# A change to a kernel

A Trainium2 kernel in raw Bass. Each change is traced through the code before it is run; then its result is given, and at the end why.

## The inputs

From the reference program:

~~~python
kernel_name = 'mk_decoder_postln_d1_seqx_r8_d9b96c'
~~~

The reference program's inputs, by name, type and shape:

~~~text
x: float32 [1, 1024, 128]
ctx_1024: float32 [1, 6404, 128]
L0_attn_U: float32 [128, 32]
L0_xattn_Wq: float32 [128, 128]
L0_xattn_bq: float32 [128]
L0_xattn_Wk: float32 [128, 128]
L0_xattn_bk: float32 [128]
L0_xattn_Wv: float32 [128, 128]
L0_xattn_bv: float32 [128]
L0_xattn_Wo: float32 [128, 128]
L0_xattn_bo: float32 [128]
L0_ffn_clip_x: float32 [1]
L0_ffn_clip_down: float32 [1]
L0_ffn_w_gate: float32 [352, 128]
L0_ffn_w_up: float32 [352, 128]
L0_ffn_w_down: float32 [128, 352]
~~~

## The kernel

This version passes the check below. Parts that the changes do not touch are left out, as marked.

~~~python
import math
from contextlib import ExitStack
import concourse.bass as bass
from concourse import mybir
F32 = mybir.dt.float32
BF16 = mybir.dt.bfloat16
I32 = mybir.dt.int32
ALU = mybir.AluOpType
ACT = mybir.ActivationFunctionType
AX = mybir.AxisListType
P = 128
D = 128
R = 32
T = 1024
TQ = T // P
HQ = 512
S = 6404
NT = -(-S // P)
LAST = S - (NT - 1) * P
CT = 3
NC = NT // CT
CK = CT * P
H = 16
DH = D // H
G = 4
NG = H // G
R2 = 2
G2 = G // R2
KR = 59
W2 = P // R2
K_LOAD = 16 * 3 * R2
Q_LOAD = 16 * 4 * R2
BU = 3
KS = 4
BPC = CT * G // BU
NP = 8
VPC = 4
AHEAD = 5
V_AHEAD = 2 * VPC
DVE_ROWS = 5
PHASES = NG * (T // HQ)
LAST_UNITS = (CT - 1) * G + 1
LAST_BPC = LAST_UNITS // BU
BPP = (NC - 1) * BPC + LAST_BPC
BLOCKS = PHASES * BPP
I = 352
IT = -(-I // P)
ISPANS = [(P, 0, 2), (I - 2 * P, 2, 3)]
EPS = 1e-5
QMAX = 127.0
ROUND = 1.5 * 2.0 ** 23
SCORE_LIMIT = 60.0
SCALE = float(DH) ** -0.5
LOG2E = math.log2(math.e)
QSCALE = SCALE * LOG2E
EW = 512
EH = EW // 2
E_BLOCK = BPC - 2
E_UNITS = NC - 2
EXP2_LEAD = 0x3aae0400
EXP2 = [753.2197875976562, 522.0919799804688, 180.93934631347656,
        41.8090705871582, 7.287810325622559]
E_MIN = -116.0
E_STEPS = 12
E_TAKEN = 4
assert NT == NC * CT and 2 * BPC == NP and NC % KS == 1 and NG % KS == 0 and LAST <= P // G
assert LAST_UNITS % BU == 0 and LAST_BPC == 3 and BLOCKS % NP == 0
def decoder_layer(nc, x, ctx_in, U, Wq, bq, Wk, bk, Wv, bv, Wo, bo, clip_x, clip_down,
                  w_gate, w_up, w_down, out, score_limit=SCORE_LIMIT):
    stack = ExitStack()
    with stack:
        def sb(name, shape, dt=F32):
            return stack.enter_context(nc.sbuf_tensor(name, shape, dt))
        def sem(name):
            return stack.enter_context(nc.semaphore(name))
        k_parts_dram = nc.dram_tensor("k_parts_dram", [NC, 3, P, CK], BF16, kind="Internal")
        q_parts_dram = nc.dram_tensor("q_parts_dram", [2, 3, P, HQ], BF16, kind="Internal")
        shift_dram = nc.dram_tensor("shift_dram", [2, NG, 3, G, HQ], BF16, kind="Internal")
        ps = stack.enter_context(nc.psum_tensor("ps", [P, 8, 512], F32))
        ACC = [6, 7]
# ... lines 81 to 122 left out
        bias_turned = sb("bias_turned", [2, D])
        k_parts = sb("k_parts", [P, 4, 3, CK], BF16)
        q_parts = sb("q_parts", [P, 2, 3, HQ], BF16)
        qf = sb("qf", [P, 2, HQ])
        qr = sb("qr", [P, 2, HQ])
        k_abs = sb("k_abs", [P, NC])
        q_abs = sb("q_abs", [P, 2])
        kq_max = sb("kq_max", [P, 3])
# ... lines 131 to 135 left out
        v_op = sb("v_op", [P, 2, CT, G * (DH + 1)])
        probs = sb("probs", [P, NP, BU, 512])
        e_t = sb("e_t", [P, EW])
        e_f = sb("e_f", [P, EW])
        e_u = sb("e_u", [P, EW])
        e_pow = sb("e_pow", [P, EW], I32)
        acc_sb = sb("acc_sb", [P, HQ])
        acc_t = sb("acc_t", [P, HQ // R, R])
        att_rden = sb("att_rden", [P, HQ // R])
        att_rows = sb("att_rows", [P, HQ])
# ... lines 146 to 166 left out
        act_s = sb("act_s", [P, 8])
        gu_s = sb("gu_s", [P, 2, IT])
        xq_t = sb("xq_t", [P, T], BF16)
        probs_flat = probs.rearrange("p n u t -> p (n u t)")
        attn_e = probs_flat[:, (NP * BU * 512 - TQ * T):].rearrange("p (j t) -> p j t", j=TQ)
        kr = probs[:, 0].rearrange("p u t -> p (u t)").rearrange("p (k t) -> p k t", k=4)
        hq = k_parts.rearrange("p a b c -> p (a b c)")[:, 0:IT * T].rearrange("p (i t) -> p i t", i=IT)
# ... lines 174 to 193 left out
        k_loaded = [sem(f"k_loaded{i}") for i in range(KS)]
        q_loaded = [sem("q_loaded0"), sem("q_loaded1")]
        v_staged = sem("v_staged")
        scores_done, probs_ready, values_done = sem("scores_done"), sem("probs_ready"), sem("values_done")
        acc_step, e_step, e_probs = sem("acc_step"), sem("e_step"), sem("e_probs")
        e_pow_ready = sem("e_pow_ready")
        att_ready, o_written = sem("att_ready"), sem("o_written")
        g_k_loaded, g_q_loaded = sem("g_k_loaded"), sem("g_q_loaded")
        g_scores_done, g_max_taken = sem("g_scores_done"), sem("g_max_taken")
# ... lines 203 to 205 left out
        class Chain:
            def __init__(self, engine, semaphore):
                self.engine, self.semaphore, self.count = engine, semaphore, 0
            def step(self, instruction):
                self.count += 1
                instruction.then_inc(self.semaphore, 1)
                self.engine.wait_ge(self.semaphore, self.count)
        x_rows = x.rearrange("a (p j) d -> (a p) j d", j=TQ)
        out_rows = out.rearrange("a (p j) d -> (a p) j d", j=TQ)
        ctx_flat = ctx_in.rearrange("a s d -> (a s) d")
        ctx_rows = ctx_flat[0:(NT - 1) * P, :].rearrange("(p j) d -> p j d", j=NT - 1)
        def row_bc(ap):
            v = ap.rearrange("(a n) -> a n", a=1)
            return bass.AP(v.tensor, v.offset, [[0, P], [1, ap.shape[0]]])
        def e_count(ph, c):
            return ph * E_UNITS + max(c - 1, 0) + 1
        def e_low(ap):
            return ap.bitcast(mybir.dt.int16).rearrange("p (t w) -> p t w", w=2)[:, :, 0]
        block = stack.enter_context(nc.Block())
        def load_k(sp, slot, chunk, group, signal, counter=None, count=None):
            src = k_parts_dram[chunk, 0, group, :]
            rows = P // (NG * R2)
            starts = [[sp.snap(src.offset + n * (P * CK) + r * (rows * CK)) for r in range(R2)]
                      for n in range(3)]
            if counter is not None:
                sp.wait_ge(counter, count)
            for r in range(R2):
                for part, (a, copies) in enumerate(((0, 3), (24, 3), (48, 1))):
                    sp.dma_start(k_op[W2 * r + a:W2 * r + a + DH * copies, slot, :, :
                                      ].rearrange("p i t -> p (i t)"),
                                 bass.AP(src.tensor, starts[part][r],
                                         [[G2 * CK, DH], [0, copies], [1, G2 * CK]])
                                 ).then_inc(signal, 16)
        def load_q(sp, slot, half, group_rows, group, signal, counter=None, count=None):
            src = q_parts_dram[half, 0, group_rows, :]
            rows = P // (NG * R2)
# ... lines 242 to 314 left out
            def load_ctx(c0, k):
                sp.dma_start(ctx_nat[:, k % 4], ctx_rows[:, bass.ds((c0 + k) * CT, CT), :]
                             ).then_inc(ctx_loaded[k % 4], 16)
            def store_k(c0, k):
                sp.wait_ge(k_parts_ready, c0 + (k + 1))
                sp.dma_start(k_parts_dram[c0 + k].rearrange("a p t -> p a t"), k_parts[:, k % 4]
                             ).then_inc(k_parts_written[k % 4], 16)
# ... lines 322 to 374 left out
            def all_written():
                for slot in range(4):
                    sp.wait_ge(k_parts_written[slot], 16 * len(range(slot, NC, 4)))
# ... lines 378 to 389 left out
                def load(slot, before, chunk, group):
                    load_k(sp, slot, chunk, slice(32 * group, 32 * group + 32), k_loaded[slot],
                           scores_done, before + AHEAD)
# ... lines 393 to 413 left out
        def _(pool):
# ... lines 415 to 435 left out
            def third_part(c0, k):
                pool.wait_ge(k_mid_ready, c0 + (k + 1))
                pool.tensor_tensor(k_parts[:, k % 4, 2, :], kr[:, k % 4, :], k_parts[:, k % 4, 1, :],
                                   ALU.subtract).then_inc(k_parts_ready, 1)
# ... lines 440 to 462 left out
            pool.tensor_tensor(
                x1_bo[:], x1[:],
                bass.AP(bo_bc[:].tensor, bo_bc[:].offset, [list(bo_bc[:].ap[0]), [0, TQ], [1, D]]),
                ALU.add).then_inc(x1_bo_ready, 1)
            def stage(slot, m, tile, head):
                pool.wait_ge(v_ready, NC + 1)
                pool.wait_ge(values_done, m * VPC + VPC)
                pool.tensor_copy(
                    v_op[:, slot].rearrange("p j (h d) -> p j h d", h=G),
                    v_all[:, bass.ds(tile, CT), head:head + G, :]).then_inc(v_staged, 1)
            def powers(ph, c):
                pool.wait_ge(e_step, E_STEPS * (e_count(ph, c) - 1) + 2)
                pool.tensor_scalar(e_pow[:], e_low(e_t[:]), float(2 ** 23), float(EXP2_LEAD),
                                   ALU.mult, ALU.add).then_inc(e_pow_ready, 1)
            for ph in range(PHASES):
                for c in range(NC):
                    m = ph * NC + c
                    stage(m % 2, m, c * CT, ph % NG * G)
                    if c != 1 and c < NC - 1:
                        powers(ph, c)
        @block.scalar
        def _(act):
            chain = Chain(act, act_step)
# ... lines 486 to 493 left out
            act.activation(y_sq[:], y_rhs[0:R, :], ACT.Square).then_inc(act_setup, 1)
            def turn_ctx(c0, k, first):
                act.wait_ge(ctx_turned, c0 + (k + 1))
                if not (first and k < 2):
                    act.wait_ge(v_projected, c0 + (k - 1))
                act.activation(ctx_t[:, k % 2, :], ps[:, k % 2, 0:CK], ACT.Copy).then_inc(ctx_t_ready, 1)
            def whole(c0, k, first):
                act.wait_ge(k_projected, c0 + (k + 1))
                if not (first and k < 2):
                    act.wait_ge(k_r_ready, c0 + (k - 1))
                act.activation(kf[:, k % 2, :], ps[:, 2 + k % 2, 0:CK], ACT.Identity,
                               bias=bias_cols[:, 0:1]).then_inc(kf_ready, 1)
            def first_part(c0, k, first):
                if not first:
                    act.wait_ge(k_parts_written[k % 4], c0 * 4 + 16 * (k // 4))
                act.wait_ge(kf_ready, c0 + (k + 1))
                act.activation(k_parts[:, k % 4, 0, :], kf[:, k % 2, :], ACT.Copy
                               ).then_inc(k_hi_ready, 1)
            def second_part(c0, k):
                act.wait_ge(k_r_ready, c0 + (k + 1))
                act.activation(k_parts[:, k % 4, 1, :], kr[:, k % 4, :], ACT.Copy
                               ).then_inc(k_mid_ready, 1)
            def prepare(c0, k, first, fresh):
                if not fresh or k >= 1:
                    if first and k == 1:
                        act.wait_ge(dve_setup, V_BIAS)
                    whole(c0, k - 1, first)
                turn_ctx(c0, k, first)
                if not fresh or k >= 1:
                    first_part(c0, k - 1, first)
                if not fresh or k >= 2:
                    second_part(c0, k - 2)
# ... lines 526 to 549 left out
            for half in range(2):
                act.wait_ge(pe_setup, SETUP_Q + half)
                chain.step(act.activation(qf[:, half, :], ps[:, 6 + half, :], ACT.Identity,
                                          bias=bias_cols[:, 1:2], scale=QSCALE))
                act.activation(q_parts[:, half, 0, :], qf[:, half, :], ACT.Copy).then_inc(act_setup, 1)
            with act.Fori(2, NC // 4) as r:
                for k in range(4):
# ... lines 557 to 563 left out
            act.wait_ge(k_parts_ready, NC)
            def exponentials(b, count, columns=BU * 512):
                act.wait_ge(scores_done, count)
                bank = BU * (b % 2)
                act.activation(probs[:, b % NP].rearrange("p u t -> p (u t)")[:, 0:columns],
                               ps[:, bank:bank + BU, :].rearrange("p u t -> p (u t)")[:, 0:columns],
                               ACT.Exp, scale=1.0 / LOG2E).then_inc(probs_ready, 1)
            def shared(s):
                return BU * 512 - EW if s == E_BLOCK else BU * 512
            for ph in range(PHASES):
                f = ph * BPP
                for s in range(BPC):
                    exponentials(f + s, f + (s + 1 + AHEAD), shared(s))
                for s in range(BPC, 2 * BPC):
                    exponentials(f + s, f + (s + 1 + AHEAD))
                with act.Fori(0, E_UNITS // 2) as r:
                    for s in range(2 * BPC, 4 * BPC):
                        exponentials(f + s, r * (2 * BPC) + (f + s + 1 + AHEAD), shared(s % BPC))
                for s in range((NC - 1) * BPC, BPP):
                    exponentials(f + s, f + (s + 1 + AHEAD))
            act.wait_ge(pe_tail, TAIL_ATT_T)
            act.activation(o_t[32 * (NG - 1):P, HQ:T], ps[32 * (NG - 1):P, 1, :], ACT.Copy
                           ).then_inc(act_tail, 1)
            act.preload_act_table(ACT.Sqrt)
            def norm(signal, target):
                act.wait_ge(dve_tail, signal)
                for j in range(DVE_ROWS, TQ):
                    last = act.activation(target[:, j, :], res[:, j, :], ACT.Identity,
                                          scale=rstd[:, j:j + 1], bias=shift[:, j:j + 1])
                return last
# ... lines 594 to 617 left out
        def spread(dve, js):
            for j in js:
                last = dve.bn_stats(stats[:, j, :], res[:, j, :])
            return last
        def moments(dve):
            for j in range(TQ):
                last = dve.bn_aggr(mean_var[:, j, :], stats[:, j, :])
            return last
        def normalise(dve, target, js):
            for j in js:
                last = dve.tensor_scalar(target[:, j, :], res[:, j, :], mean_var[:, j, 0:1],
                                         rstd[:, j:j + 1], ALU.subtract, ALU.mult)
            return last
        @block.vector
        def _(dve):
# ... lines 633 to 672 left out
            def ffn_weights():
                dve.wait_ge(ffn_w_loaded, FFN_LOADS)
                for rows, a, b in ISPANS:
                    dve.tensor_reduce(w_gu_max[0:rows, :, a:b], w_gu[0:rows, :, a:b, :], AX.X, ALU.max,
                                      apply_absolute_value=True)
                chain.step(dve.tensor_reduce(w_dn_s[:, 0:1], w_dn[:], AX.X, ALU.max,
                                             apply_absolute_value=True))
                for rows, a, b in ISPANS:
                    dve.tensor_scalar(w_gu_scale[0:rows, :, a:b], w_gu_max[0:rows, :, a:b], 1.0 / QMAX,
                                      None, ALU.mult)
                chain.step(dve.tensor_scalar(w_dn_s[:, 1:2], w_dn_s[:, 0:1], 1.0 / QMAX, None, ALU.mult))
                for rows, a, b in ISPANS:
                    dve.reciprocal(w_gu_inv[0:rows, :, a:b], w_gu_scale[0:rows, :, a:b])
                chain.step(dve.reciprocal(w_dn_s[:, 2:3], w_dn_s[:, 1:2]))
                each = [(w_gu[0:rows, n, i, :], w_gu_inv[0:rows, n, i:i + 1], w_gu_q[0:rows, n, i, :])
                        for rows, a, b in ISPANS for i in range(a, b) for n in range(2)]
                each.append((w_dn[:], w_dn_s[:, 2:3], w_dn_q[:]))
                for w, inv, _ in each:
                    last = dve.tensor_scalar(w, w, inv, QMAX, ALU.mult, ALU.min)
                chain.step(last)
                for w, _, _ in each:
                    last = dve.tensor_scalar(w, w, -QMAX - 1.0, ROUND, ALU.max, ALU.add)
                chain.step(last)
                for w, _, q in each:
                    last = dve.tensor_scalar(q, w, ROUND, None, ALU.subtract)
                dve.tensor_scalar(dn_diag[:], ident[:], w_dn_s[:, 1:2], None, ALU.mult)
                chain.step(last)
            ffn_weights()
            chain.step(dve.memset(gmax[:], 0.0))
            dve.wait_ge(attn_e_ready, TQ)
            chain.step(dve.reciprocal(attn_rden[:], attn_den[:]))
            dve.wait_ge(pe_setup, SETUP_OT)
            for j in range(TQ):
# ... lines 706 to 735 left out
            def largest():
                dve.wait_ge(k_abs_ready, NC)
                dve.tensor_reduce(kq_max[:, 0:1], k_abs[:], AX.X, ALU.max)
                chain.step(dve.tensor_reduce(kq_max[:, 1:2], q_abs[:], AX.X, ALU.max))
                dve.tensor_tensor(kq_max[:, 2:3], kq_max[:, 0:1], kq_max[:, 1:2], ALU.mult
                                  ).then_inc(dve_setup, 1)
# ... lines 742 to 753 left out
            dve.tensor_tensor(v_all[:, NT - 1].rearrange("p (g k) d -> p g k d", k=G),
                              v_all[:, NT - 1].rearrange("p (g k) d -> p g k d", k=G),
                              bass.AP(last_rows[:].tensor, last_rows[:].offset,
                                      [list(last_rows[:].ap[0]), [0, NG], [1, G], [0, DH + 1]]),
                              ALU.mult).then_inc(v_ready, 1)
            def add_acc(ph):
                dve.wait_ge(values_done, V_AHEAD + VPC * NC * (ph + 1))
                acc_chain.step(dve.tensor_copy(acc_sb[:], ps[:, ACC[0], :]))
                acc_chain.step(dve.tensor_tensor(acc_sb[:], acc_sb[:], ps[:, ACC[1], :], ALU.add))
            acc_chain = Chain(dve, acc_step)
            halves = (slice(0, EH), slice(EH, EW))
            def take(ph, c):
                block = ph * BPP + c * BPC + E_BLOCK
                bank = BU * (block % 2) + BU - 1
                done = E_STEPS * (e_count(ph, c) - 1)
                dve.wait_ge(scores_done, block + 1 + AHEAD)
                for cols in halves:
                    score = ps[:, bank, 512 - EW + cols.start:512 - EW + cols.stop]
                    dve.tensor_scalar(e_t[:, cols], score, E_MIN, ROUND, ALU.max, ALU.add
                                      ).then_inc(e_step, 1)
                for n, cols in enumerate(halves):
                    score = ps[:, bank, 512 - EW + cols.start:512 - EW + cols.stop]
                    dve.wait_ge(e_step, done + n + 1)
                    dve.scalar_tensor_tensor(out=e_f[:, cols], in0=score, scalar=E_MIN,
                                             in1=e_low(e_t[:, cols]), op0=ALU.max, op1=ALU.subtract
                                             ).then_inc(e_step, 1)
            def power(ph, c):
                block = ph * BPP + c * BPC + E_BLOCK
                done = E_STEPS * (e_count(ph, c) - 1)
                for i, a in enumerate(reversed(EXP2[1:])):
                    u = e_f if i == 0 else e_u
                    for n, cols in enumerate(halves):
                        dve.wait_ge(e_step, done + 2 + 2 * i + n + 1)
                        dve.scalar_tensor_tensor(out=e_u[:, cols], in0=u[:, cols], scalar=a,
                                                 in1=e_f[:, cols], op0=ALU.add, op1=ALU.mult
                                                 ).then_inc(e_step, 1)
                for n, cols in enumerate(halves):
                    dve.wait_ge(e_step, done + E_STEPS - 2 + n + 1)
                    dve.wait_ge(e_pow_ready, e_count(ph, c))
                    dve.scalar_tensor_tensor(
                        out=probs[:, block % NP, BU - 1, 512 - EW + cols.start:512 - EW + cols.stop],
                        in0=e_u[:, cols], scalar=EXP2[0], in1=e_pow[:, cols].bitcast(F32),
                        op0=ALU.add, op1=ALU.mult).then_inc(e_probs, 1)
            def turn_acc():
                acc_chain.step(dve.transpose(acc_t[:].rearrange("p n d -> p (n d)"), acc_sb[:]))
                acc_chain.step(dve.reciprocal(att_rden[:], acc_t[:, :, DH]))
                acc_chain.step(dve.tensor_tensor(
                    acc_t[:, :, 0:DH], acc_t[:, :, 0:DH],
                    bass.AP(att_rden[:].tensor, att_rden[:].offset,
                            [list(att_rden[:].ap[0]), [1, HQ // R], [0, DH]]), ALU.mult))
            for ph in range(PHASES):
                take(ph, 0)
                if ph:
                    add_acc(ph - 1)
                power(ph, 0)
                if ph:
                    turn_acc()
                    if ph > 1:
                        dve.wait_ge(o_written, 16 * G * (ph - 1))
                    dve.transpose(att_rows[:], acc_t[:].rearrange("p n d -> p (n d)")).then_inc(att_ready, 1)
                for c in range(2, NC - 1):
                    take(ph, c)
                    power(ph, c)
            dve.wait_ge(x1_bo_ready, 1)
            for b in range(2):
                dve.wait_ge(pe_tail, TAIL_WO[b])
# ... lines 820 to 846 left out
            def norm(std, target):
                dve.wait_ge(act_tail, std)
                chain.step(dve.reciprocal(rstd[:], rstd[:]))
                dve.scalar_tensor_tensor(out=shift[:], in0=mean_var[:, :, 0], scalar=-1.0, in1=rstd[:],
                                         op0=ALU.mult, op1=ALU.mult).then_inc(dve_tail, 1)
                normalise(dve, target, range(DVE_ROWS)).then_inc(dve_tail, 1)
# ... lines 853 to 855 left out
            def global_scale(column, signal):
                dve.wait_ge(pe_tail, signal)
                dve.tensor_reduce(gmax_row[:, column:column + 1], ps[0:1, 2, 0:P], AX.X, ALU.max
                                  ).then_inc(dve_tail, 1)
                dve.wait_ge(pe_tail, signal + 1)
                chain.step(dve.tensor_scalar(act_s[:, 2 * column:2 * column + 1], ps[:, 2, P:P + 1],
                                             sig[:, column:column + 1], None, ALU.mult))
                dve.reciprocal(act_s[:, 2 * column + 1:2 * column + 2],
                               act_s[:, 2 * column:2 * column + 1]).then_inc(dve_tail, 1)
# ... lines 865 to 917 left out
        def _(pe):
# ... lines 919 to 931 left out
            def turn(c0, k, first):
                pe.wait_ge(ctx_loaded[k % 4], c0 * 4 + 16)
                if not (first and k < 2):
                    pe.wait_ge(ctx_t_ready, c0 + (k - 1))
                for j in range(CT):
                    last = pe.transpose(ps[:, k % 2, P * j:P * j + P], ctx_nat[:, k % 4, j, :], ident[:])
                last.then_inc(ctx_turned, 1)
            def project(c0, k, first):
                pe.wait_ge(ctx_t_ready, c0 + (k + 1))
                if not (first and k < 2):
                    pe.wait_ge(kf_ready, c0 + (k - 1))
                    pe.wait_ge(v_ready, c0 + (k - 1))
                pe.matmul(ps[:, 2 + k % 2, 0:CK], wk_turned[:], ctx_t[:, k % 2, :],
                          start=True, stop=True).then_inc(k_projected, 1)
                for j in range(CT):
                    last = pe.matmul(ps[:, 4 + k % 2, P * j:P * j + P],
                                     ctx_t[:, k % 2, P * j:P * j + P], wv_sb[:], start=True, stop=True)
                last.then_inc(v_projected, 1)
            def prepare(c0, k):
                turn(c0, k, False)
                project(c0, k - 1, False)
# ... lines 953 to 971 left out
            def attend(j):
                pe.wait_ge(attn_e_ready, j + 1)
                for b in range(2):
                    last = pe.matmul(ps[:, 4 + b, :], x_nat[:, j, :], attn_e[:, j, HQ * b:HQ * b + HQ],
                                     start=(j == 0), stop=(j == TQ - 1), skip_group_check=True)
                if j == TQ - 1:
                    last.then_inc(attn_o_done, 1)
# ... lines 979 to 1034 left out
            def score(kslot, q, bank, j, k, a):
                i, r = divmod(k, R2)
                return pe.matmul(ps[a:a + P // G, bank, :],
                                 k_op[W2 * r:W2 * r + KR, kslot, i, P * j + a:P * j + a + P // G],
                                 q_op[W2 * r:W2 * r + KR, q, i, :], start=True, stop=True,
                                 skip_group_check=True)
            def scores(kslot, q, ph, last_chunk, s):
                banks = [BU * ((ph * BPP + s) % 2) + u for u in range(BU)]
                packed = last_chunk and s == LAST_BPC - 1
                if packed:
                    for k in range(0, G, R2):
                        score(kslot, q, banks[BU - 1], CT - 1, k, P // G * k)
                for u in range(BU - packed):
                    j, k = divmod(s * BU + u, G)
                    for a in range(0, P, P // G):
                        last = score(kslot, q, banks[u], j, k, a)
                if packed:
                    for k in range(1, G, R2):
                        last = score(kslot, q, banks[BU - 1], CT - 1, k, P // G * k)
                last.then_inc(scores_done, 1)
            def values(slot, first_block, j, last_chunk, count=1, first=False, a=0, b=HQ):
                packed = last_chunk and j == CT - 1
                for k in range(G):
                    block, u = divmod(j * G + (0 if packed else k), BU)
                    for h in range(R2):
                        if packed and h != k // G2:
                            continue
                        last = pe.matmul(ps[32 * k:32 * k + DH + 1, ACC[h], a:b],
                                         v_op[W2 * h:W2 * h + W2, slot, j, (DH + 1) * k:(DH + 1) * (k + 1)],
                                         probs[W2 * h:W2 * h + W2, (first_block + block) % NP, u, a:b],
                                         start=first, stop=True, skip_group_check=True)
                last.then_inc(values_done, count)
            def chunk(ph, c, i=None, reach=0):
                m = ph * NC + c
                q = ph % 2
                f = ph * BPP + c * BPC
                def at(count, step):
                    return count if i is None else pe.to_reg(i * (reach * step) + count)
                def wait(signal, count):
                    if i is not None:
                        pe.wait_ge(consts_ready, 1)
                    pe.wait_ge(signal, count)
                for s in range(LAST_BPC if c == NC - 1 else BPC):
                    if s == 0 and c:
                        wait(e_step, at(E_STEPS * (e_count(ph, c - 1) - 1) + E_TAKEN,
                                        E_STEPS))
                    wait(probs_ready, at(f + s + 1, BPC))
                    scores(m % KS, q, ph, c == NC - 1, s)
                    if s == 2 and m + 1 < PHASES * NC:
                        wait(k_loaded[(m + 1) % KS], at(K_LOAD * ((m + 1) // KS + 1), K_LOAD // KS))
                    if m == 0:
                        continue
                    slot = 1 - m % 2
                    if s == 0:
                        wait(v_staged, at(m, 1))
                    if c == 0:
                        if s < CT:
                            values(slot, f - LAST_BPC, s, True, count=2 if s == 1 else 1)
                    elif c == NC - 1:
                        if s == 2:
                            pe.wait_ge(e_probs, 2 * e_count(ph, c - 1))
                        values(slot, f - BPC, s, False, count=2 if s == 1 else 1)
                    elif s == 0:
                        if c == 1 and ph:
                            pe.wait_ge(acc_step, ACC_STEPS * (ph - 1) + 2)
                        values(slot, f - BPC, 0, False, first=c == 1)
                    elif s == 3:
                        wait(e_probs, at(2 * e_count(ph, c - 1), 2))
                        values(slot, f - BPC, 2, False)
                    else:
                        values(slot, f - BPC, 1, False, a=(s - 1) * (HQ // 2), b=s * (HQ // 2))
            pe.wait_ge(k_loaded[0], K_LOAD)
            for ph in range(PHASES):
                pe.wait_ge(q_loaded[ph % 2], Q_LOAD * (ph // 2 + 1))
                chunk(ph, 0)
                chunk(ph, 1)
                with pe.Fori(0, (NC - 5) // KS) as i:
                    for c in range(2, 2 + KS):
                        chunk(ph, c, i, KS)
                for c in range(NC - 3, NC):
                    chunk(ph, c)
            def project_out(half):
                for st in range(4):
                    j = 4 * half + st
                    last = pe.matmul(ps[:, WO_BANKS[half], P * st:P * st + P],
                                     o_t[:, P * j:P * j + P], wo_sb[:], start=True, stop=True)
                last.then_inc(pe_tail, 1)
            pe.wait_ge(o_written, 16 * G * NG)
            pe.wait_ge(probs_ready, BLOCKS + 1)
            project_out(0)
            pe.wait_ge(v_staged, PHASES * NC)
            for j in range(CT):
                pe.wait_ge(probs_ready, BLOCKS + min(j + 1, 2))
                values((PHASES * NC - 1) % 2, BLOCKS - LAST_BPC, j, True, count=2 if j == 1 else 1)
            pe.wait_ge(acc_step, LAST_ACC)
            for j in range(4):
                last = pe.transpose(ps[:, 0, P * j:P * j + P], acc_sb[:, P * j:P * j + P], ident[:])
# ... lines 1132 to 1158 left out
            def spread_max(column, at, first):
                pe.wait_ge(dve_tail, at)
                pe.transpose(ps[0:1, 2, 0:P], gmax[:, column:column + 1], ident[:]).then_inc(pe_tail, 1)
                pe.wait_ge(dve_tail, at + 1)
                pe.matmul(ps[:, 2, P:P + 1], ones_row[:], gmax_row[:, first:first + 1], start=True,
                          stop=True).then_inc(pe_tail, 1)
# ... lines 1165 to 1186 left out
W_LOADS = 16 * 6
FFN_LOADS = 16 * 7
SETUP_XT, SETUP_YT, SETUP_BIAS, SETUP_NROW, SETUP_NCOL, SETUP_OT, SETUP_X1T = 1, 2, 3, 4, 5, 6, 7
SETUP_Q = 8
SETUP_BOUND = 10
ACC_STEPS = 5
LAST_ACC = ACC_STEPS * (PHASES - 1) + 2
V_XT, V_Y, V_BIAS, V_YL, V_NROW, V_NORMS, V_RES, V_VAR, V_X1, V_KQ = 1, 2, 3, 4, 5, 6, 7, 8, 9, 10
ACT_SIG, ACT_OT, ACT_STD1, ACT_X1T, ACT_Q = 2, 3, 4, 5, 6
TAIL_WO, TAIL_ACC_T, TAIL_ATT_T = (1, 6), 2, 5
TAIL_DN_BC, TAIL_W_T, TAIL_MAX2, TAIL_GU, TAIL_MAX3, TAIL_DOWN = 3, 4, 7, 9, 15, 17
WO_BANKS = [2, 6]
TAIL_VAR2, TAIL_NORM2, TAIL_X2, TAIL_GM2, TAIL_S2, TAIL_XQ = 4, 7, 8, 9, 11, 12
TAIL_GU_FREE = 12
TAIL_GM3, TAIL_S3, TAIL_HQ, TAIL_VAR3, TAIL_NORM3, TAIL_OUT = 16, 18, 19, 22, 23, 24
ACT_STD2, ACT_X2, ACT_XR, ACT_SILU, ACT_HR, ACT_STD3, ACT_OUT = 2, 3, 4, 5, 8, 10, 11
_INS = ['x', 'ctx_1024', 'L0_attn_U', 'L0_xattn_Wq', 'L0_xattn_bq', 'L0_xattn_Wk', 'L0_xattn_bk',
        'L0_xattn_Wv', 'L0_xattn_bv', 'L0_xattn_Wo', 'L0_xattn_bo', 'L0_ffn_clip_x',
        'L0_ffn_clip_down', 'L0_ffn_w_gate', 'L0_ffn_w_up', 'L0_ffn_w_down']
def kernel(**inputs):
# ... lines 1207 to 1212 left out
    for name in _INS:
        a = _np.ascontiguousarray(inputs[name])
        arrays[f"in_{name}_dram"] = a
        args.append(nc.dram_tensor(f"in_{name}_dram", a.shape, _mybir.dt.from_np(a.dtype),
                                   kind="ExternalInput").ap())
    args.append(nc.dram_tensor("out_0_dram", (1, T, D), F32, kind="ExternalOutput").ap())
# ... lines 1219 to 1222 left out
~~~

## The check

Each version is built for the chip and then run in the instruction-level simulator with its race detector on. The run must end, and the outputs must be finite and agree with the reference within bounds. A version can fail by a data race, a semaphore race, a deadlock, NaN or inf, wrong values, a read of memory that it has not written, or a refusal by the build. The simulator fills memory that was never written with NaN and refuses most reads of bytes that still belong to an earlier tile.

## Change 1, to the kernel above

~~~diff
--- before.py
+++ after.py
@@ -55,15 +55,20 @@
 QSCALE = SCALE * LOG2E
 EW = 512
 EH = EW // 2
-E_BLOCK = BPC - 2
-E_UNITS = NC - 2
-EXP2_LEAD = 0x3aae0400
-EXP2 = [753.2197875976562, 522.0919799804688, 180.93934631347656,
-        41.8090705871582, 7.287810325622559]
+E_LOOP = 4
+E_TURN = ((0, 2), (1, 1), (2, 0), (2, 3), (3, 2))
+E_FIRST = 2
+E_AT = ([(0, 0)] + [(c + k, t) for c in range(E_FIRST, NC - 3, E_LOOP) for k, t in E_TURN] +
+        [(NC - 3, 2), (NC - 2, 1), (NC - 1, 0)])
+E_UNITS = len(E_AT)
+EXP2_OFF = 2
+EXP2_LEAD = 0x3a8bec00 - EXP2_OFF * 2 ** 23
+EXP2 = [9.525652885437012, 28.199888229370117, 45.54460906982422, 132.23011779785156]
 E_MIN = -116.0
-E_STEPS = 12
-E_TAKEN = 4
+E_STEPS = 4
+E_AHEAD = 2
 assert NT == NC * CT and 2 * BPC == NP and NC % KS == 1 and NG % KS == 0 and LAST <= P // G
+assert E_LOOP == KS and E_FIRST == 2
 assert LAST_UNITS % BU == 0 and LAST_BPC == 3 and BLOCKS % NP == 0
 def decoder_layer(nc, x, ctx_in, U, Wq, bq, Wk, bk, Wv, bv, Wo, bo, clip_x, clip_down,
                   w_gate, w_up, w_down, out, score_limit=SCORE_LIMIT):
@@ -123,8 +128,7 @@
         bias_turned = sb("bias_turned", [2, D])
         k_parts = sb("k_parts", [P, 4, 3, CK], BF16)
         q_parts = sb("q_parts", [P, 2, 3, HQ], BF16)
-        qf = sb("qf", [P, 2, HQ])
-        qr = sb("qr", [P, 2, HQ])
+        q_work = sb("q_work", [P, 4, HQ])
         k_abs = sb("k_abs", [P, NC])
         q_abs = sb("q_abs", [P, 2])
         kq_max = sb("kq_max", [P, 3])
@@ -136,9 +140,9 @@
         v_op = sb("v_op", [P, 2, CT, G * (DH + 1)])
         probs = sb("probs", [P, NP, BU, 512])
         e_t = sb("e_t", [P, EW])
-        e_f = sb("e_f", [P, EW])
-        e_u = sb("e_u", [P, EW])
-        e_pow = sb("e_pow", [P, EW], I32)
+        e_f0 = sb("e_f", [P, EW])
+        e_u0 = sb("e_u", [P, EW])
+        e_pow0 = sb("e_pow", [P, EW], I32)
         acc_sb = sb("acc_sb", [P, HQ])
         acc_t = sb("acc_t", [P, HQ // R, R])
         att_rden = sb("att_rden", [P, HQ // R])
@@ -167,6 +171,10 @@
         act_s = sb("act_s", [P, 8])
         gu_s = sb("gu_s", [P, 2, IT])
         xq_t = sb("xq_t", [P, T], BF16)
+        qf, qr = q_work[:, 0:2, :], q_work[:, 2:4, :]
+        e_f = [e_f0[:], q_work[:, 0, :]]
+        e_u = [e_u0[:], q_work[:, 1, :]]
+        e_pow = [e_pow0[:], q_work[:, 2, :].bitcast(I32)]
         probs_flat = probs.rearrange("p n u t -> p (n u t)")
         attn_e = probs_flat[:, (NP * BU * 512 - TQ * T):].rearrange("p (j t) -> p j t", j=TQ)
         kr = probs[:, 0].rearrange("p u t -> p (u t)").rearrange("p (k t) -> p k t", k=4)
@@ -196,7 +204,8 @@
         v_staged = sem("v_staged")
         scores_done, probs_ready, values_done = sem("scores_done"), sem("probs_ready"), sem("values_done")
         acc_step, e_step, e_probs = sem("acc_step"), sem("e_step"), sem("e_probs")
-        e_pow_ready = sem("e_pow_ready")
+        e_rounded, e_taken = sem("e_rounded"), sem("e_taken")
+        e_pow_ready, e_square_ready = sem("e_pow_ready"), sem("e_square_ready")
         att_ready, o_written = sem("att_ready"), sem("o_written")
         g_k_loaded, g_q_loaded = sem("g_k_loaded"), sem("g_q_loaded")
         g_scores_done, g_max_taken = sem("g_scores_done"), sem("g_max_taken")
@@ -217,8 +226,8 @@
         def row_bc(ap):
             v = ap.rearrange("(a n) -> a n", a=1)
             return bass.AP(v.tensor, v.offset, [[0, P], [1, ap.shape[0]]])
-        def e_count(ph, c):
-            return ph * E_UNITS + max(c - 1, 0) + 1
+        def e_count(ph, c, t):
+            return ph * E_UNITS + sum(at <= (c, t) for at in E_AT)
         def e_low(ap):
             return ap.bitcast(mybir.dt.int16).rearrange("p (t w) -> p t w", w=2)[:, :, 0]
         block = stack.enter_context(nc.Block())
@@ -470,16 +479,26 @@
                 pool.tensor_copy(
                     v_op[:, slot].rearrange("p j (h d) -> p j h d", h=G),
                     v_all[:, bass.ds(tile, CT), head:head + G, :]).then_inc(v_staged, 1)
-            def powers(ph, c):
-                pool.wait_ge(e_step, E_STEPS * (e_count(ph, c) - 1) + 2)
-                pool.tensor_scalar(e_pow[:], e_low(e_t[:]), float(2 ** 23), float(EXP2_LEAD),
+            def powers(ph, c, t):
+                n = e_count(ph, c, t)
+                f, u, pow2 = e_f[n % 2], e_u[n % 2], e_pow[n % 2]
+                if n > 2:
+                    pool.wait_ge(e_probs, E_AHEAD + 2 * (n - 2))
+                pool.wait_ge(e_rounded, 2 * n)
+                pool.tensor_scalar(pow2, e_low(e_t[:]), float(2 ** 23), float(EXP2_LEAD),
                                    ALU.mult, ALU.add).then_inc(e_pow_ready, 1)
+                pool.wait_ge(e_taken, 2 * n)
+                pool.tensor_scalar(u, f, EXP2[0], None, ALU.add).then_inc(e_square_ready, 1)
+                pool.wait_ge(e_square_ready, 2 * n - 1)
+                pool.tensor_tensor(u, u, f, ALU.mult).then_inc(e_square_ready, 1)
             for ph in range(PHASES):
                 for c in range(NC):
                     m = ph * NC + c
-                    stage(m % 2, m, c * CT, ph % NG * G)
-                    if c != 1 and c < NC - 1:
-                        powers(ph, c)
+                    for t in range(BPC):
+                        if t == 2:
+                            stage(m % 2, m, c * CT, ph % NG * G)
+                        if (c, t) in E_AT:
+                            powers(ph, c, t)
         @block.scalar
         def _(act):
             chain = Chain(act, act_step)
@@ -568,19 +587,20 @@
                 act.activation(probs[:, b % NP].rearrange("p u t -> p (u t)")[:, 0:columns],
                                ps[:, bank:bank + BU, :].rearrange("p u t -> p (u t)")[:, 0:columns],
                                ACT.Exp, scale=1.0 / LOG2E).then_inc(probs_ready, 1)
-            def shared(s):
-                return BU * 512 - EW if s == E_BLOCK else BU * 512
+            def chunk(ph, c, i=None):
+                f = ph * BPP + c * BPC
+                for t in range(LAST_BPC if c == NC - 1 else BPC):
+                    count = f + t + 1 + AHEAD
+                    exponentials(f + t, count if i is None else i * (E_LOOP * BPC) + count,
+                                 BU * 512 - EW if (c, t) in E_AT else BU * 512)
             for ph in range(PHASES):
-                f = ph * BPP
-                for s in range(BPC):
-                    exponentials(f + s, f + (s + 1 + AHEAD), shared(s))
-                for s in range(BPC, 2 * BPC):
-                    exponentials(f + s, f + (s + 1 + AHEAD))
-                with act.Fori(0, E_UNITS // 2) as r:
-                    for s in range(2 * BPC, 4 * BPC):
-                        exponentials(f + s, r * (2 * BPC) + (f + s + 1 + AHEAD), shared(s % BPC))
-                for s in range((NC - 1) * BPC, BPP):
-                    exponentials(f + s, f + (s + 1 + AHEAD))
+                for c in range(E_FIRST):
+                    chunk(ph, c)
+                with act.Fori(0, (NC - 3 - E_FIRST) // E_LOOP) as i:
+                    for c in range(E_FIRST, E_FIRST + E_LOOP):
+                        chunk(ph, c, i)
+                for c in range(NC - 3, NC):
+                    chunk(ph, c)
             act.wait_ge(pe_tail, TAIL_ATT_T)
             act.activation(o_t[32 * (NG - 1):P, HQ:T], ps[32 * (NG - 1):P, 1, :], ACT.Copy
                            ).then_inc(act_tail, 1)
@@ -699,6 +719,7 @@
                 chain.step(last)
             ffn_weights()
             chain.step(dve.memset(gmax[:], 0.0))
+            dve.sem_inc(e_probs, E_AHEAD)
             dve.wait_ge(attn_e_ready, TQ)
             chain.step(dve.reciprocal(attn_rden[:], attn_den[:]))
             dve.wait_ge(pe_setup, SETUP_OT)
@@ -762,38 +783,45 @@
                 acc_chain.step(dve.tensor_tensor(acc_sb[:], acc_sb[:], ps[:, ACC[1], :], ALU.add))
             acc_chain = Chain(dve, acc_step)
             halves = (slice(0, EH), slice(EH, EW))
-            def take(ph, c):
-                block = ph * BPP + c * BPC + E_BLOCK
+            def take(ph, c, t):
+                n = e_count(ph, c, t)
+                block = ph * BPP + c * BPC + t
                 bank = BU * (block % 2) + BU - 1
-                done = E_STEPS * (e_count(ph, c) - 1)
+                f = e_f[n % 2]
+                if n > 1:
+                    dve.wait_ge(e_pow_ready, n - 1)
                 dve.wait_ge(scores_done, block + 1 + AHEAD)
                 for cols in halves:
-                    score = ps[:, bank, 512 - EW + cols.start:512 - EW + cols.stop]
-                    dve.tensor_scalar(e_t[:, cols], score, E_MIN, ROUND, ALU.max, ALU.add
-                                      ).then_inc(e_step, 1)
-                for n, cols in enumerate(halves):
-                    score = ps[:, bank, 512 - EW + cols.start:512 - EW + cols.stop]
-                    dve.wait_ge(e_step, done + n + 1)
-                    dve.scalar_tensor_tensor(out=e_f[:, cols], in0=score, scalar=E_MIN,
+                    dve.tensor_scalar(e_t[:, cols], ps[:, bank, cols], E_MIN, ROUND + EXP2_OFF,
+                                      ALU.max, ALU.add).then_inc(e_rounded, 1)
+                for i, cols in enumerate(halves):
+                    dve.wait_ge(e_rounded, 2 * (n - 1) + i + 1)
+                    dve.scalar_tensor_tensor(out=f[:, cols], in0=ps[:, bank, cols], scalar=E_MIN,
                                              in1=e_low(e_t[:, cols]), op0=ALU.max, op1=ALU.subtract
+                                             ).then_inc(e_taken, 1)
+            def cube(ph, c, t):
+                n = e_count(ph, c, t)
+                f, u = e_f[n % 2], e_u[n % 2]
+                dve.wait_ge(e_square_ready, 2 * n)
+                for cols in halves:
+                    dve.scalar_tensor_tensor(out=f[:, cols], in0=u[:, cols], scalar=EXP2[2],
+                                             in1=f[:, cols], op0=ALU.add, op1=ALU.mult
                                              ).then_inc(e_step, 1)
-            def power(ph, c):
-                block = ph * BPP + c * BPC + E_BLOCK
-                done = E_STEPS * (e_count(ph, c) - 1)
-                for i, a in enumerate(reversed(EXP2[1:])):
-                    u = e_f if i == 0 else e_u
-                    for n, cols in enumerate(halves):
-                        dve.wait_ge(e_step, done + 2 + 2 * i + n + 1)
-                        dve.scalar_tensor_tensor(out=e_u[:, cols], in0=u[:, cols], scalar=a,
-                                                 in1=e_f[:, cols], op0=ALU.add, op1=ALU.mult
-                                                 ).then_inc(e_step, 1)
-                for n, cols in enumerate(halves):
-                    dve.wait_ge(e_step, done + E_STEPS - 2 + n + 1)
-                    dve.wait_ge(e_pow_ready, e_count(ph, c))
-                    dve.scalar_tensor_tensor(
-                        out=probs[:, block % NP, BU - 1, 512 - EW + cols.start:512 - EW + cols.stop],
-                        in0=e_u[:, cols], scalar=EXP2[0], in1=e_pow[:, cols].bitcast(F32),
-                        op0=ALU.add, op1=ALU.mult).then_inc(e_probs, 1)
+            def power(ph, c, t):
+                n = e_count(ph, c, t)
+                f, u, pow2 = e_f[n % 2], e_u[n % 2], e_pow[n % 2]
+                block = ph * BPP + c * BPC + t
+                done = E_STEPS * (n - 1)
+                for i, cols in enumerate(halves):
+                    dve.wait_ge(e_step, done + i + 1)
+                    dve.scalar_tensor_tensor(out=f[:, cols], in0=f[:, cols], scalar=EXP2[3],
+                                             in1=pow2[:, cols].bitcast(F32), op0=ALU.add, op1=ALU.mult
+                                             ).then_inc(e_step, 1)
+                for i, cols in enumerate(halves):
+                    dve.wait_ge(e_step, done + 2 + i + 1)
+                    dve.scalar_tensor_tensor(out=probs[:, block % NP, BU - 1, cols], in0=u[:, cols],
+                                             scalar=EXP2[1], in1=f[:, cols], op0=ALU.add, op1=ALU.mult
+                                             ).then_inc(e_probs, 1)
             def turn_acc():
                 acc_chain.step(dve.transpose(acc_t[:].rearrange("p n d -> p (n d)"), acc_sb[:]))
                 acc_chain.step(dve.reciprocal(att_rden[:], acc_t[:, :, DH]))
@@ -802,18 +830,23 @@
                     bass.AP(att_rden[:].tensor, att_rden[:].offset,
                             [list(att_rden[:].ap[0]), [1, HQ // R], [0, DH]]), ALU.mult))
             for ph in range(PHASES):
-                take(ph, 0)
-                if ph:
-                    add_acc(ph - 1)
-                power(ph, 0)
-                if ph:
-                    turn_acc()
-                    if ph > 1:
-                        dve.wait_ge(o_written, 16 * G * (ph - 1))
-                    dve.transpose(att_rows[:], acc_t[:].rearrange("p n d -> p (n d)")).then_inc(att_ready, 1)
-                for c in range(2, NC - 1):
-                    take(ph, c)
-                    power(ph, c)
+                for n, at in enumerate(E_AT):
+                    take(ph, *at)
+                    if n > 1:
+                        power(ph, *E_AT[n - 1])
+                    elif n == 0 and ph:
+                        power(ph - 1, *E_AT[-1])
+                    cube(ph, *at)
+                    if n == 0:
+                        power(ph, *at)
+                        if ph:
+                            add_acc(ph - 1)
+                            turn_acc()
+                            if ph > 1:
+                                dve.wait_ge(o_written, 16 * G * (ph - 1))
+                            dve.transpose(att_rows[:], acc_t[:].rearrange("p n d -> p (n d)")
+                                          ).then_inc(att_ready, 1)
+            power(PHASES - 1, *E_AT[-1])
             dve.wait_ge(x1_bo_ready, 1)
             for b in range(2):
                 dve.wait_ge(pe_tail, TAIL_WO[b])
@@ -1064,45 +1097,59 @@
                                          probs[W2 * h:W2 * h + W2, (first_block + block) % NP, u, a:b],
                                          start=first, stop=True, skip_group_check=True)
                 last.then_inc(values_done, count)
-            def chunk(ph, c, i=None, reach=0):
+            def chunk(ph, c, i=None):
                 m = ph * NC + c
                 q = ph % 2
                 f = ph * BPP + c * BPC
                 def at(count, step):
-                    return count if i is None else pe.to_reg(i * (reach * step) + count)
+                    return count if i is None else pe.to_reg(i * step + count)
                 def wait(signal, count):
                     if i is not None:
                         pe.wait_ge(consts_ready, 1)
                     pe.wait_ge(signal, count)
+                def wait_unit(signal, ahead, ph_u, c_u, t):
+                    turn = 0 if i is None else 1
+                    if (c_u + turn * E_LOOP, t) in E_AT:
+                        n = e_count(ph_u, c_u + turn * E_LOOP, t) - turn * len(E_TURN)
+                        wait(signal, at(ahead + 2 * n, 2 * len(E_TURN)))
+                def made(back, j, a=0, b=HQ, count=1, first=False):
+                    ph_v, c_v = (ph, c - back) if c >= back else (ph - 1, c - back + NC)
+                    if ph_v < 0:
+                        return
+                    if j == 0:
+                        wait(v_staged, at(m - back + 1, KS))
+                    if a == 0:
+                        for t in range(BPC):
+                            if (t * BU + BU - 1) // G == j:
+                                wait_unit(e_probs, E_AHEAD, ph_v, c_v, t)
+                    values((m - back) % 2, ph_v * BPP + c_v * BPC, j, c_v == NC - 1, count, first, a, b)
                 for s in range(LAST_BPC if c == NC - 1 else BPC):
-                    if s == 0 and c:
-                        wait(e_step, at(E_STEPS * (e_count(ph, c - 1) - 1) + E_TAKEN,
-                                        E_STEPS))
-                    wait(probs_ready, at(f + s + 1, BPC))
+                    if c or s >= 2:
+                        wait_unit(e_taken, 0, ph, *((c, s - 2) if s >= 2 else (c - 1, s + 2)))
+                    elif ph:
+                        wait_unit(e_taken, 0, ph - 1, NC - 1, s + 1)
+                    wait(probs_ready, at(f + s + 1, KS * BPC))
                     scores(m % KS, q, ph, c == NC - 1, s)
                     if s == 2 and m + 1 < PHASES * NC:
-                        wait(k_loaded[(m + 1) % KS], at(K_LOAD * ((m + 1) // KS + 1), K_LOAD // KS))
-                    if m == 0:
-                        continue
-                    slot = 1 - m % 2
-                    if s == 0:
-                        wait(v_staged, at(m, 1))
+                        wait(k_loaded[(m + 1) % KS], at(K_LOAD * ((m + 1) // KS + 1), K_LOAD))
                     if c == 0:
-                        if s < CT:
-                            values(slot, f - LAST_BPC, s, True, count=2 if s == 1 else 1)
-                    elif c == NC - 1:
-                        if s == 2:
-                            pe.wait_ge(e_probs, 2 * e_count(ph, c - 1))
-                        values(slot, f - BPC, s, False, count=2 if s == 1 else 1)
+                        if s < 2:
+                            made(2, s + 1, count=2 - s)
+                        else:
+                            made(1, s - 2, count=s - 1)
+                    elif c == 1 and s < 2:
+                        if s == 0:
+                            made(2, 2)
                     elif s == 0:
+                        made(2, 1, a=HQ // 2)
+                    elif s == 1:
+                        made(2, 2)
+                    elif s == 2:
                         if c == 1 and ph:
                             pe.wait_ge(acc_step, ACC_STEPS * (ph - 1) + 2)
-                        values(slot, f - BPC, 0, False, first=c == 1)
-                    elif s == 3:
-                        wait(e_probs, at(2 * e_count(ph, c - 1), 2))
-                        values(slot, f - BPC, 2, False)
+                        made(1, 0, first=c == 1)
                     else:
-                        values(slot, f - BPC, 1, False, a=(s - 1) * (HQ // 2), b=s * (HQ // 2))
+                        made(1, 1, b=HQ // 2)
             pe.wait_ge(k_loaded[0], K_LOAD)
             for ph in range(PHASES):
                 pe.wait_ge(q_loaded[ph % 2], Q_LOAD * (ph // 2 + 1))
@@ -1110,7 +1157,7 @@
                 chunk(ph, 1)
                 with pe.Fori(0, (NC - 5) // KS) as i:
                     for c in range(2, 2 + KS):
-                        chunk(ph, c, i, KS)
+                        chunk(ph, c, i)
                 for c in range(NC - 3, NC):
                     chunk(ph, c)
             def project_out(half):
@@ -1119,13 +1166,18 @@
                     last = pe.matmul(ps[:, WO_BANKS[half], P * st:P * st + P],
                                      o_t[:, P * j:P * j + P], wo_sb[:], start=True, stop=True)
                 last.then_inc(pe_tail, 1)
+            last_m = PHASES * NC - 1
+            pe.wait_ge(e_probs, E_AHEAD + 2 * (E_UNITS * PHASES - 1))
+            for j in range(1, CT):
+                values((last_m - 1) % 2, BLOCKS - LAST_BPC - BPC, j, False, count=3 - j)
             pe.wait_ge(o_written, 16 * G * NG)
             pe.wait_ge(probs_ready, BLOCKS + 1)
             project_out(0)
             pe.wait_ge(v_staged, PHASES * NC)
+            pe.wait_ge(e_probs, E_AHEAD + 2 * E_UNITS * PHASES)
             for j in range(CT):
                 pe.wait_ge(probs_ready, BLOCKS + min(j + 1, 2))
-                values((PHASES * NC - 1) % 2, BLOCKS - LAST_BPC, j, True, count=2 if j == 1 else 1)
+                values(last_m % 2, BLOCKS - LAST_BPC, j, True, count=2 if j == 1 else 1)
             pe.wait_ge(acc_step, LAST_ACC)
             for j in range(4):
                 last = pe.transpose(ps[:, 0, P * j:P * j + P], acc_sb[:, P * j:P * j + P], ident[:])
~~~

### Trace

1. The diff, in order.
 - Constants: `E_AT` lists units (chunk, block), with a new `EXP2`, `EXP2_LEAD`, `E_STEPS = 4` and `E_AHEAD = 2`.
 - `qf`/`qr` merge into `q_work`. Its rows 0, 1 and 2 become the second `e_f`, `e_u` and `e_pow`.
 - New semaphores: `e_rounded`, `e_taken`, `e_square_ready`.
 - Pool: `powers` also makes a square, and `stage` moves to t == 2.
 - ACT: a `chunk` loop over 4 chunks.
 - DVE: `sem_inc(e_probs, 2)`, then `take`/`cube`/`power` in a skewed order.
 - PE: new waits, and values delayed through `made`, plus a tail.

2. Numbers: NT = 51, NC = 17, BPC = 4, BPP = 67, BLOCKS = 536, PHASES = 8. `E_AT` holds (0,0); (2,2),(3,1),(4,0),(4,3),(5,2) and the same at +4 and +8; then (14,2),(15,1),(16,0). That is 1+15+3 = 19 units, 152 over all phases. ACT runs chunks 0, 1, then 3 trips of 2..5, then 14..16, 17 in all. Loop blocks advance by 16, a multiple of NP = 8.

3. Is the polynomial right? `e_t` holds n+2, so f = score−n−2. `u` = f²+9.5257f, `cube` gives (u+45.5446)f, and `power` gives (that+132.230)·pow2·(u+28.1999). At f = −2: u = −15.051, factors 13.149 and 71.243, product 936.8. The lead 0x3a8bec00 is 2^-10·1.0931 = 1.0675e-3, giving 1.000. At f = −1.5: 16.161·81.971·1.0675e-3 = 1.4142. The integer add subtracts 2·2^23, which cancels the offset; `EXP2_LEAD` is a multiple of 1024, so fp32 holds it. At score −116 the exponent field is 117−116 = 1, still normal. Values agree.

4. Could `q_work` still be needed at unit 1? n = 1 uses index 1: `take` writes row 0 after `scores_done`, pool writes rows 2 and 1 after `e_rounded`/`e_taken`. Scores need `q_loaded[0]`, hence stored q parts. ACT copies both q halves before its `act.Fori(2, NC // 4)` K loop. `largest` chains `q_abs`. The residual q lines are left out. Size is 4·512·4 = 8192 bytes, equal to qf plus qr, and fp32 bitcast to I32 keeps the width.

5. Unit buffers. `e_t`: `take(n)` waits `e_pow_ready >= n-1`, the pool read; the DVE reads lie behind `e_taken`, which pool required before the square that `cube(n-1)` awaited. `e_u`/`e_pow`: pool waits `e_probs >= 2+2(n-2)`, so n = 3 needs 4, unit 1 finished; n = 20 needs 38, unit 18. `e_f[n%2]`: `power(n-2)` is issued before `cube(n-1)` and `take(n)`, and `take(n)` waits for its own later `e_rounded` increments before it writes `e_f`. Unwaited first uses n = 1, 2 touch different indices.

6. Step counts. `cube(1)` makes `e_step` 1,2, and `power(1)` waits 1,2, makes 3,4 and waits 3,4. Then `cube(2)` 5,6; take(3); `power(2)` with done = 4 waits 5,6. At a phase edge: take(20), power(19), cube(20), power(20). Position 1 takes and cubes only, its predecessor being finished. The final call covers unit 152. `power` at position 0 reads `e_pow` without its own `e_pow_ready` wait; `cube` waited `e_square_ready` 2n, raised by later pool instructions, and each Q7 core works its partitions in order. So the earlier write is complete.

7. PSUM reuse. Block b overwrites block b−2's third bank; ACT reads only 1024 columns, two banks, of a unit block. The waits name (c,s−2), (c−1,s+2), or in chunk 0 (16,s+1), correct because chunk 16 has 3 blocks. In the loop at c = 2, s = 0 the test sees (5,2): n = 6−5 = 1, wait 2 at trip 0 and 12 at trip 1, which is unit 6. For (6,2): 7−5 = 2, wait 4, unit 2. Chunk 14 uses (13,2) with turn 0. Both DVE reads precede the `e_taken` increments.

8. Are probs overwritten before delayed values? Tile 0 reads blocks 0,1; tile 1 blocks 1,2; tile 2 blocks 2,3. Chunk c−2: tile 0 at (c−1, s2), tile 1 halves at (c−1, s3) and (c, s0), tile 2 at (c, s1). Scores (c,s) release slot block s of c−2; block 1 is released at s1 after s0's values, block 2 at s2 after s1's. At chunk 0 the releases are (14,3),(15,0),(15,1),(15,2); chunk 15 tile 1 is at s0 and tile 2 at s1, both earlier. Chunk 1 releases (15,3),(16,0),(16,1),(16,2); chunk 16's tiles are at chunk 0 s2, s3 and chunk 1 s0. All are in time.

9. Do values wait for DVE's columns? The test (3t+2)//4 == j sends t = 0,1 to tiles 0,1 and t = 2,3 to tile 2. The half with a > 0 skips it, after the first half did it. Loop (7,1) gives n = 3 and wait 8 = 2+6, unit 3 at trip 0. Chunk 0's (4,3) gives n = 0, wait 2, which the pre-increment meets. Unit (0,0) is awaited in unrolled chunk 1. Tail waits are 304 and 306.

10. `values_done` totals: ordinary 1+1+1+1; chunk 15 1+2+1; chunk 16 1+2+1; tail 2+1 completes chunk 15. Each is 4, as `stage` and `add_acc` need. Slot parity `(m - back) % 2` matches `m % 2`, and a loop step of 4 keeps it.

11. Can the skew deadlock? `power(n)` needs take(n+1), except for the unit at position 0 of a phase and the last unit. Unit 3 (3,1) is needed at chunk 4 s3; unit 4's scores are at chunk 4 s0. Unit 5 (4,3) is needed at chunk 6 s1, take(5,2) earlier. (14,2) is needed at chunk 16 s1, take(15,1) earlier; (15,1) at next chunk 0 s0, after scores (16,0); (16,0) at chunk 0 s2, after scores (0,0). Pool's `stage` for chunk c needs PE through (c, s1), and PE needs it only at (c+1, s2). `add_acc` awaits chunk 1 s0 values; PE waits for `acc_step` only at chunk 1 s2. No cycle.

12. Tail: `project_out(0)` writes bank 2 at `probs_ready` 537, thus blocks through 534 given the offset of two. The last DVE unit is block 533, bank 5. Blocks 532 and 534 carry no unit. No conflict.

13. Remaining: `dve.sem_inc` precedes all DVE increments of `e_probs`, so one engine orders them. Register use of `to_reg` in the PE loop body is about 34 against 32, and the Trainium skill does not say what limit the builder keeps.

14. Nothing fails on the printed lines. The riskiest access is ACT overwriting a probs slot whose values now lag; PE issuing those values before the scores that raise `scores_done` closes it. The forecast is a pass, with residual doubt over omitted users of `qf`/`qr` and loop registers.

Verdict before the run: it passes the check (chance of passing: 84 in 100).

### Result

The version passed the check. It also gave the right result on a Trainium2 chip.

## Why change 1 passed

A near version failed with a data race:

~~~text
RaceCondition: Single-core race (core 0)
WRITE(probs) without proper synchronization with prior op READ(probs) which is PE instruction #10784, but this WRITE is only synchronized with PE instructions through #10733.
Prior Instruction I-15431 :  PE Matmult out=[dt.float32@ps_set+134144:[[4096, 9], [1, 512]]] in=[dt.float32@probs_set+4096:[[12288, 64], [1, 512]], dt.float32@v_op_set+45:[[216, 64], [1, 9]]] start_tensor_calc=False stop_tensor_calc=True tile_size=(64, 32) tile_position=(0, 32) 
[cut]
~~~

From that version to this one:

~~~diff
--- before.py
+++ after.py
@@ -1168,4 +1168,5 @@
                 last.then_inc(pe_tail, 1)
             last_m = PHASES * NC - 1
+            pe.wait_ge(e_probs, E_AHEAD + 2 * (E_UNITS * PHASES - 1))
             for j in range(1, CT):
                 values((last_m - 1) % 2, BLOCKS - LAST_BPC - BPC, j, False, count=3 - j)
~~~

The change delays each chunk's values, so chunk 15 of the last phase has tiles 1 and 2 left over after the loop. There `values` is called directly, without the unit wait inside `made`. Tile 1 reads block 530, whose third unit DVE's `power` for unit 151, (15,1), writes. That call is issued after `take(7, 16, 0)`, late in the phase. `probs_ready` counts ACT, not DVE, and ACT leaves that unit's last 512 columns to DVE. The one line that orders this read of PE behind DVE is `pe.wait_ge(e_probs, E_AHEAD + 2 * (E_UNITS * PHASES - 1))`, which is 2 + 2·151 = 304.

The near version lacks exactly this line. Its message names the read: `probs_set+4096` is slot 2, unit 2, and 529 + 1 = 530 is 2 mod 8. `v_op_set+45` is slot 0, tile 1, head 1; the output is bank 6 at partition 32. The WRITE's instruction is cut, but it is likely the DVE write of unit 151, synchronised only through PE #10733 by the `scores_done` wait of `take(7, 16, 0)` before it: from the last matmul of block 533's scores to this read the code issues 51 matmuls, and 10733 + 51 is 10784. PE would read the slot's old contents. The rule comes from the code and the message: a consumer must be ordered behind every producer of its columns, here by a wait on each producer's counter. Whether the near version gives wrong values on a chip is not run.

The trace in hindsight. The forecast was right. Step 9 decided it: it traced which tile waits for which unit and recounted the tail waits as 304 and 306, the first being the line the near version lacks. It gave that line only one short sentence, and step 14 named ACT's reuse of a probs slot as the riskiest access instead. Step 4 rested partly on left-out users of q_work. Step 13's register count of about 34 against 32 was a guess; the result settles that the build accepts the loop, not the count. The pass and the right result on the chip also settle the residual doubt over q_work for this run.

To carry over. When consumption is delayed past a loop and finished by direct calls in a tail, check that the tail repeats the wait on each producer's counter that the loop's helper supplied, especially where two engines fill parts of one buffer.
